# A change to a kernel

A Trainium2 kernel in raw Bass. Each change is traced through the code before it is run; then its result is given, and at the end why.

## The inputs

From the reference program:

~~~python
kernel_name = 'mk_gnn_preln_d2_gnn_r8_91cdb6'
~~~

The reference program's inputs, by name, type and shape:

~~~text
x: float32 [6250, 128]
src: int32 [206250]
dst: int32 [206250]
edge_attr_50: float32 [206250, 50]
edge_type_3: int32 [206250]
node_type_3: int32 [6250]
L0_gnn_emb_table: float32 [3, 128]
L0_gnn_W: float32 [3, 128, 128]
L0_gnn_att_src: float32 [3, 128]
L0_gnn_att_dst: float32 [3, 128]
L0_gnn_bias: float32 [3, 128]
L1_gnn_fW1: float32 [50, 128]
L1_gnn_fb1: float32 [128]
L1_gnn_fW2: float32 [128, 128]
L1_gnn_fb2: float32 [128]
L1_gnn_dW: float32 [128, 128]
L1_gnn_db: float32 [128]
L1_gnn_uW1: float32 [128, 128]
L1_gnn_ub1: float32 [128]
L1_gnn_uW2: float32 [128, 128]
L1_gnn_ub2: float32 [128]
~~~

## The kernel

This version passes the check below. Parts that the changes do not touch are left out, as marked.

~~~python
import numpy as np
import concourse.bass as bass
from concourse import mybir
from contextlib import ExitStack
N, D, NT, RBF = 6250, 128, 3, 50
E = 206250
P = 128
CH = 6
UE = CH * P
SL = 6
NU = -(-E // (UE * SL)) * SL
TURNS = NU // SL
UNITS = -(-E // UE)
REST = UNITS - (TURNS - 1) * SL
REST_CH = -(-(E - (UNITS - 1) * UE) // P)
# ... lines 16 to 18 left out
G = 7
TILES = -(-N // P)
GROUPS = TILES // G
GN = G * P
NP = TILES * P
NW = NP + W
# ... lines 25 to 32 left out
HALVES = ((0, 4), (4, G))
assert TILES % G == 0 and TQ <= P and GN // 2 <= 512
# ... lines 35 to 40 left out
class Held:
    def __init__(self, nc, ctx):
        sb = lambda name, shape, dt=fp32: ctx.enter_context(nc.sbuf_tensor(name, shape, dt))
# ... lines 44 to 60 left out
        self.first_x = self.plan[:, :, :].rearrange("p u c -> p (u c)")[:, 0:GN].rearrange("p (t f) -> p t f", t=G)
# ... lines 62 to 73 left out
def prepare(nc, h, a, acc, state, typ, table, project, sources):
    with ExitStack() as ctx:
        sb = lambda name, shape, dt=fp32: ctx.enter_context(nc.sbuf_tensor("pr_" + name, shape, dt))
        pb = lambda name, n=1024: ctx.enter_context(nc.psum_tensor("pr_" + name, [P, n], fp32))
        sem = lambda name: ctx.enter_context(nc.semaphore("pr_" + name))
# ... lines 79 to 86 left out
        nt_i = sb("nt_i", [PIECES, 2, GN], i32)
        nt1h = [sb(f"nt1h{s}", [PIECES, GN], bf16) for s in range(2)]
# ... lines 89 to 92 left out
        x_in, nt_in, out_done = ([sem(f"{k}{s}") for s in range(n)] for k, n in (("x_in", 3), ("nt_in", 2), ("out_done", 2)))
# ... lines 94 to 98 left out
        def part(k):
            a0, a1 = HALVES[k]
            return a0 * P, a1 * P
        def pieces(g):
            return enumerate(HALVES if g == GROUPS - 1 else ((0, G),), g + 1)
        @block.sync
        def _(sp):
            def types(g):
                sp.dma_start(nt_i[:, g % 2, :], a["node_type_3"][0:1, g * GN:(g + 1) * GN].to_broadcast([PIECES, GN])).then_inc(nt_in[g % 2], 16)
            def load_x(g):
                sp.dma_start(x[:, g, :, :], a["x"][g, :, :, :]).then_inc(x_in[g % 3], 16)
            def store(g):
                for n, (a0, a1) in pieces(g):
                    sp.wait_ge(s_feat, n)
                    sp.wait_ge(s_as, n)
                    sp.dma_start(table[g * GN + a0 * P:g * GN + a1 * P, :].rearrange("(t p) r -> p t r", p=P),
                                 rows[:, g % SLOTS, a0:a1, :]).then_inc(out_done[g > 0], 16)
# ... lines 116 to 149 left out
            sp.wait_ge(out_done[0], 16)
            sp.wait_ge(out_done[1], 16 * GROUPS)
        @block.gpsimd
        def _(pool):
# ... lines 154 to 161 left out
            for k, pad in enumerate((state[0:64, :, NP:NW], acc[:, :, NP:NW])):
# ... lines 163 to 178 left out
        def _(pe):
# ... lines 180 to 188 left out
            def turn(g):
                for n, (a0, a1) in pieces(g):
# ... lines 191 to 193 left out
                    for t in range(a0, a1):
                        last = nc.tensor.transpose(ps_x[:, t * P:(t + 1) * P], rows[:, g % SLOTS, t, 0:D], h.ident)
                    last.then_inc(s_turn, 1)
            def score_rows(g, k):
# ... lines 198 to 201 left out
                nc.tensor.matmul(ps_l[0:64, n0:n1], rows_w[:, :], acc[:, 0, g * GN + n0:g * GN + n1], start=True, stop=True).then_inc(s_row, 1)
            def back(g):
                if g:
                    pe.wait_ge(s_as, g)
                for k in range(2):
# ... lines 207 to 209 left out
                    for t in range(*HALVES[k]):
                        last = nc.tensor.transpose(ps_s[:, 8 * t:8 * t + 2 * NT], state[0:2 * NT, 0, g * GN + t * P:g * GN + (t + 1) * P],
# ... lines 212 to 238 left out
        def _(act):
            def targets(g):
                for k in range(2):
                    n0, n1 = part(k)
                    act.wait_ge(s_row, 2 * g + k + 1)
                    nc.scalar.copy(state[0:64, 0, g * GN + n0:g * GN + n1], ps_l[0:64, n0:n1]).then_inc(s_target, 1)
            def sources_of(g):
                for n, (a0, a1) in pieces(g):
                    act.wait_ge(s_back, n)
                    nc.scalar.copy(rows[:, g % SLOTS, a0:a1, D + 1:ROW],
                                   ps_s[:, 8 * a0:8 * a1].rearrange("p (t k) -> p t k", k=8)[:, :, NT:2 * NT]).then_inc(s_as, 1)
# ... lines 250 to 254 left out
            def normal(g):
                act.wait_ge(s_shift, g + 1)
                if g >= SLOTS:
                    act.wait_ge(out_done[0], 16)
# ... lines 259 to 276 left out
        def _(dve):
            def normalised(g):
                dve.wait_ge(s_relu, g + 1)
                dve.wait_ge(s_emb, g + 1)
                for n, (a0, a1) in pieces(g):
                    own = rows[:, g % SLOTS, a0:a1, 0:D]
                    nc.vector.tensor_tensor(own, own, ps_e[:, a0 * P:a1 * P].rearrange("p (t f) -> p t f", t=a1 - a0), ALU.add).then_inc(s_feat, 1)
            def turned(g):
                for n, (a0, a1) in pieces(g):
                    dve.wait_ge(s_turn, n)
                    nc.vector.tensor_copy(acc[:, 0, g * GN + a0 * P:g * GN + a1 * P], ps_x[:, a0 * P:a1 * P]).then_inc(s_xt, 1)
# ... lines 288 to 303 left out
            def split_embeddings():
# ... lines 305 to 315 left out
                for k in range(2):
                    dve.wait_ge(s_pieces, 5 + k)
                    nc.vector.scalar_tensor_tensor(out=piece[2][:, :], in0=piece[k][:, :], scalar=h.third[0:PIECES, k:k + 1], in1=piece[2][:, :],
                                                   op0=ALU.mult, op1=ALU.add).then_inc(s_pieces, 1)
            def weights():
# ... lines 321 to 324 left out
                nc.vector.tensor_tensor(rows_w[:, 32:32 + NT], rows_w[:, 0:NT], rows_w[:, NT:2 * NT], ALU.add).then_inc(s_score, 1)
# ... lines 326 to 334 left out
            def windows():
# ... lines 336 to 341 left out
                nc.vector.tensor_scalar(h.narrow[:, :], h.wide[:, :], -1.0, 1.0, ALU.mult, ALU.add)
                nc.vector.tensor_scalar(h.passes[:, :], h.wide[:, :], PASSES - 1.0, 1.0, ALU.mult, ALU.add).then_inc(s_steps, 1)
# ... lines 344 to 363 left out
def start_pass(nc, dve, h, r, steps, key_ready, begun, bank, typ=None, less_key=None):
# ... lines 365 to 370 left out
    link(nc.vector.tensor_scalar(base, h.ubase[:, :], h.narrow[:, :], h.sweep[:, :], ALU.mult, ALU.add))
    nc.vector.tensor_copy(h.base_i[:, :], base)
    link(nc.vector.tensor_tensor(rel, h.dst[:, :, :], base.unsqueeze(2).to_broadcast([P, NU, CH]), ALU.subtract))
    link(nc.vector.scalar_tensor_tensor(out=h.sweep[:, :], in0=h.wide[:, :], scalar=float(W), in1=h.sweep[:, :], op0=ALU.mult, op1=ALU.add))
    link(nc.vector.tensor_scalar(h.key[:, :, :], rel, -0.5, None, ALU.is_gt))
    link(nc.vector.scalar_tensor_tensor(out=h.key[:, :, :], in0=rel, scalar=W - 0.5, in1=h.key[:, :, :], op0=ALU.is_lt, op1=ALU.mult))
    if typ is not None:
        link(nc.vector.scalar_tensor_tensor(out=rel, in0=typ[:, :, :], scalar=float(W), in1=rel, op0=ALU.mult, op1=ALU.add))
    link(nc.vector.scalar_tensor_tensor(out=rel, in0=rel, scalar=1.0, in1=h.key[:, :, :], op0=ALU.add, op1=ALU.mult))
    if typ is None:
# ... lines 381 to 383 left out
    if less_key is not None:
        nc.vector.tensor_scalar(less_key, rel, -1.0, -STEP, ALU.add, ALU.mult).then_inc(key_ready, 1)
    else:
        nc.vector.tensor_scalar(h.key[:, :, :], rel, -1.0, None, ALU.add).then_inc(key_ready, 1)
    dve.wait_ge(key_ready, r + 1)
    dve.sem_inc(begun, 1)
def bases(nc, engine, h, first, count):
    return nc.values_load_multi_w_load_instructions(h.base_i[0:1, bass.ds(first, count)], engines=[engine],
                                                    min_val=0, max_val=N,
                                                    skip_runtime_bounds_check_because="a destination is a node, a padding edge's is N")[1]
def turns(eng, body):
    body(0, True, SL)
    with eng.Fori(1, TURNS - 1) as i:
# ... lines 397 to 403 left out
def slot(unit):
    return unit % SL
# ... lines 406 to 414 left out
def carry_turns(eng, body):
    body(0, True, SL, 0)
    with eng.Fori(1, SPAN) as i:
        body(i, False, SL, 0)
    with eng.Fori(1, CARRIED) as t, eng.Fori(0, SPAN) as j:
        body(SPAN * t + j, False, SL, t, j)
    with eng.Fori(SPAN * CARRIED, TURNS - 1) as i:
# ... lines 422 to 428 left out
class Carry:
# ... lines 430 to 440 left out
    def collect(self, nc, sp, table, b, q):
        todo = range(q * P // (SPAN * LOADS), (q + 1) * P // (SPAN * LOADS))
        for first in range(todo[0], todo[-1] + 1, 8):
            part = range(first, min(first + 8, todo[-1] + 1))
            rows = nc.values_load_multi_w_load_instructions(
                self.lists[:, b, part[0]:part[-1] + 1], engines=[mybir.EngineType.SP], min_val=0, max_val=N - 1,
                skip_runtime_bounds_check_because="a source is a node")[1]
            for p, row in zip(part, rows):
                sp.dma_start(self.stage[p:p + 1, b, :], table[bass.ds(row, 1), :]).then_inc(self.rows_in, 16)
def load_indices(nc, sp, a, h, idx, idx_in, gathered, landed, carry, table, xg, xg_free, ahead=lambda r, i, v: None):
# ... lines 451 to 458 left out
    def deliver(r, t, b):
        sp.wait_ge(carry.rows_in, 16 * P * (r * CARRIED + t))
        sp.sem_inc(carry.turn, 1)
        sp.wait_ge(xg_free, r * UNITS + SPAN * t * SL + CARRY_SLOT + 1)
# ... lines 463 to 478 left out
    with sp.Fori(0, passes) as r:
# ... lines 480 to 482 left out
        with sp.Fori(0, CARRIED // 2 - 1) as p:
# ... lines 484 to 498 left out
def gather_units(pool, passes, table, xg, width, idx, idx_in, gathered, xg_free, pool_turn, carry):
    with pool.Fori(0, passes) as r:
        def turn(i, first, count, carried=None):
            for s in range(count):
                if s % LOAD == 0:
                    pool.wait_ge(idx_in[s // LOAD], 16 * (r * TURNS + i + 1))
                pool.wait_ge(xg_free, r * UNITS + (XS if first else i * SL + s + 1))
                pool.sem_inc(pool_turn, 1)
                taken = carried is not None and s == CARRY_SLOT
# ... lines 508 to 511 left out
        with pool.Fori(1, SPAN) as i:
            turn(i, False, SL)
        with pool.Fori(1, SPANS - 1) as t:
            turn(SPAN * t, False, SL, t)
            with pool.Fori(1, SPAN) as j:
                turn(SPAN * t + j, False, SL)
        turn(SPAN * CARRIED, False, SL, CARRIED)
        with pool.Fori(SPAN * CARRIED + 1, TURNS - 1) as i:
# ... lines 520 to 523 left out
def attention_edges(nc, h, a, acc, state, typ, table, project, sources):
    with ExitStack() as ctx:
        sb = lambda name, shape, dt=fp32: ctx.enter_context(nc.sbuf_tensor("ae_" + name, shape, dt))
        pb = lambda name, n=512: ctx.enter_context(nc.psum_tensor("ae_" + name, [P, n], fp32))
        sem = lambda name: ctx.enter_context(nc.semaphore("ae_" + name))
# ... lines 529 to 542 left out
        ps_y = project.ring[:, 0:1024]
# ... lines 544 to 546 left out
        scores = ps_y[:, :].rearrange("p (h k) -> p h k", h=2)[:, :, 0:HALF]
# ... lines 548 to 578 left out
        def _(act):
            nc.scalar.copy(acc[:, 1:NT, 0:NP], acc[:, 0, 0:NP].unsqueeze(1).to_broadcast([P, NT - 1, NP]))
            with act.Fori(0, pass_count(act, h)) as r:
# ... lines 582 to 586 left out
                def copy_sums(n, fresh):
                    if not fresh:
# ... lines 589 to 594 left out
                def raw(n, s, fresh):
                    if not fresh:
# ... lines 597 to 607 left out
                def turn(i, first, count):
                    for s in range(count):
                        n = r * UNITS + i * SL + s + 1
# ... lines 611 to 623 left out
                n = (r + 1) * UNITS
                last, before = slot(UNITS - 1), slot(UNITS - 2)
# ... lines 626 to 637 left out
        def _(pe):
# ... lines 639 to 641 left out
            with pe.Fori(0, pass_count(pe, h)) as r:
                def sums(n, s, chunks, fresh, count=CH):
                    if 0 in chunks:
                        pe.wait_ge(s_e, n)
                        if not fresh:
                            pe.wait_ge(s_by_key, n - 1)
                    for c in chunks:
                        last = nc.tensor.matmul(ps_k[0:KEYS, 0:D + 1], by_chunk[s % 3][:, c, :], xg[:, s % XS, c, 0:D + 1], start=(c == 0), stop=(c == count - 1))
                    if count - 1 in chunks:
                        last.then_inc(s_sum, 1)
                def back(n, fresh):
                    pe.wait_ge(s_by_key, n)
                    if not fresh:
# ... lines 655 to 660 left out
                def targets(n, base, fresh):
                    if not fresh:
# ... lines 663 to 672 left out
                def turn(i, first, count):
                    base = bases(nc, mybir.EngineType.PE, h, i * SL, count)
                    for s in range(count):
                        n = r * UNITS + i * SL + s + 1
# ... lines 677 to 679 left out
                        if lag3:
                            sums(n - 3, s - 3, range(0, CH // 2), first and s == 3)
# ... lines 682 to 684 left out
                        if lag3:
                            sums(n - 3, s - 3, range(CH // 2, CH), False)
# ... lines 687 to 692 left out
                n = (r + 1) * UNITS
                last, before = slot(UNITS - 1), slot(UNITS - 2)
                highest_row(n - 1)
                sums(n - 2, slot(UNITS - 3), range(CH), False)
# ... lines 697 to 700 left out
                sums(n - 1, before, range(CH), False)
                maxima(n, last)
                back(n - 1, False)
                sums(n, last, range(REST_CH), False, REST_CH)
# ... lines 705 to 711 left out
        def _(dve):
# ... lines 713 to 716 left out
            with dve.Fori(0, pass_count(dve, h)) as r:
# ... lines 718 to 721 left out
                def score(n, s, i, carried, j):
# ... lines 723 to 727 left out
                    nc.vector.tensor_reduce(out=sc[:, s % 2, :], in_=pick[:, :, :], op=ALU.add, axis=AX.X).then_inc(s_score, 1)
                def mask(n, s):
                    dve.wait_ge(s_raw, n)
                    nc.vector.scalar_tensor_tensor(out=scores, in0=off[:, s % 2, :, :].rearrange("p (h c) k -> p h (c k)", h=2), scalar=-1.0,
                                                   in1=scores, op0=ALU.mult, op1=ALU.add).then_inc(s_masked, 1)
                def leaky(n, s):
                    dve.wait_ge(s_upper, n)
                    nc.vector.scalar_tensor_tensor(out=by_half[s % 3], in0=scores, scalar=SLOPE, in1=upper[:, :].rearrange("p (h k) -> p h k", h=2),
                                                   op0=ALU.mult, op1=ALU.add).then_inc(s_leaky, 1)
# ... lines 737 to 751 left out
                def subtract(n, s):
                    dve.wait_ge(s_less, n)
                    nc.vector.tensor_tensor(by_chunk[s % 3], by_chunk[s % 3], less_max[s % 2].unsqueeze(1).to_broadcast([P, CH, KEYS]),
                                            ALU.add).then_inc(s_sub, 1)
                def scale(n, s, base, fresh, final):
                    win = bass.ds(base, W)
                    dve.wait_ge(s_rescale, n)
                    if not fresh:
# ... lines 760 to 764 left out
                def add_sums(n, base, final):
# ... lines 766 to 769 left out
                    nc.vector.tensor_tensor(acc[:, :, win], acc[:, :, win], kv(ps_a[:, 0:KEYS]), ALU.add)
                    nc.vector.tensor_tensor(state[64:65, :, win], state[64:65, :, win], kv(ps_a[64:65, KEYS:2 * KEYS]), ALU.add).then_inc(s_den, 1)
                def step(n, s, i, unit, base, stages, fresh, carried=None, j=0, late=0):
# ... lines 773 to 784 left out
                    if rescaled:
                        scale(n - 3, s - 3, base(3), fresh and s == 3, late > 1)
# ... lines 787 to 792 left out
                def turn(i, first, count, carried, j=0):
                    back = 0 if first else 4
                    base = bases(nc, mybir.EngineType.DVE, h, i * SL - back, count - 2 + back)
                    for s in range(count):
                        step(r * UNITS + i * SL + s + 1, s, i, i * SL + s, lambda k: base[s + back - k],
# ... lines 798 to 801 left out
                base = bases(nc, mybir.EngineType.DVE, h, UNITS - 4, 4)
                for q in range(4):
                    step((r + 1) * UNITS + q + 1, slot(UNITS) + q, None, None, lambda k: base[q + 4 - k], range(q + 1, 5), False, late=q + 1)
                dve.wait_ge(s_den, (r + 1) * UNITS)
            dve.sem_inc(merged, 1)
            dve.wait_ge(project.loaded, 48)
            for t in range(1, NT):
                nc.vector.tensor_tensor(project.bias[:, 0, :], project.bias[:, 0, :], project.bias[:, t, :], ALU.add).then_inc(project.summed, 1)
                dve.wait_ge(project.summed, t)
PAIRS = ((0, 1), (2, 3), (4, 5), (6,))
class Project:
    def __init__(self, nc, ctx):
        sb = lambda name, shape: ctx.enter_context(nc.sbuf_tensor("pj_" + name, shape, fp32))
# ... lines 815 to 820 left out
        self.loaded, self.summed, self.first_in, self.firsts, self.pairs, self.moved, self.spread, self.raised = (
            ctx.enter_context(nc.semaphore("pj_" + k)) for k in "loaded summed first_in firsts pairs moved spread raised".split())
# ... lines 823 to 837 left out
    def first(self, nc, acc, g, half):
        for k in range(*HALVES[half]):
# ... lines 840 to 852 left out
def part_counts():
    order = [(k, 0) for k in range(G)]
    order += [(g * G + k, t) for g in range(GROUPS) for run in RUNS for t in range(1, NT) for k in run]
    return {part: n + 1 for n, part in enumerate(order)}
def finish_attention(nc, h, a, acc, table, y, project, sources):
    with ExitStack() as ctx:
        sb = lambda name, shape, dt=fp32: ctx.enter_context(nc.sbuf_tensor("fa_" + name, shape, dt))
        pb = lambda name: ctx.enter_context(nc.psum_tensor("fa_" + name, [P, 1024], fp32))
        sem = lambda name: ctx.enter_context(nc.semaphore("fa_" + name))
# ... lines 862 to 866 left out
        ht = sb("ht", [P, GN])
        ps_h, ps_m = pb("ps_h"), pb("ps_m")
        ps_den = ps_m[:, 0:NT * TILES].rearrange("p (t j) -> p t j", t=NT)
        x_in, stored = ([sem(f"{k}{s}") for s in range(n)] for k, n in (("x_in", GROUPS), ("stored", 2)))
        (s_den, s_inverted, db_in, epsilon, s_bias, s_xb, s_scaled, s_part, s_stats, s_var,
         s_dev, s_inv, s_shift, s_relu, s_late, s_y, s_turned, s_ht, s_hd, s_hdc) = (sem(k) for k in (
# ... lines 873 to 878 left out
        def _(sp):
            def load_x(g):
                sp.dma_start(rows(g), a["x"][g, :, :, :]).then_inc(x_in[g], 16)
            def store(g, a0=0, a1=G, late=0):
                sp.wait_ge(s_hdc, g + 1 + late)
                sp.dma_start(table[g * GN + a0 * P:g * GN + a1 * P, :].rearrange("(t p) r -> p t r", p=P), hd[:, g % 2, a0:a1, :]).then_inc(stored[g % 2], 16)
# ... lines 885 to 892 left out
            for n, k in enumerate((1, 0)):
                store(GROUPS - 1, *HALVES[k], n)
# ... lines 895 to 897 left out
        def _(pool):
            def add_bias(g):
# ... lines 900 to 903 left out
                for a0, a1 in HALVES:
                    nc.gpsimd.tensor_tensor(rows(g)[:, a0:a1, :], rows(g)[:, a0:a1, :],
                                            project.bias[:, 0, :].unsqueeze(1).to_broadcast([P, a1 - a0, D]),
                                            ALU.add).then_inc(s_bias if g else s_xb, 1)
            def add_scaled(g):
                for k, (a0, a1) in enumerate(HALVES):
                    pool.wait_ge(s_bias, 2 * g - 1 + k)
                    pool.wait_ge(s_scaled, 2 * g - 1 + k)
                    nc.gpsimd.tensor_tensor(rows(g)[:, a0:a1, :], rows(g)[:, a0:a1, :], scaled[:, g % 2, a0:a1, :], ALU.add).then_inc(s_xb, 1)
            def add_relu(g):
                pool.wait_ge(s_relu, 2 * g + 2)
                nc.gpsimd.tensor_tensor(y[:, g, :, :], rows(g), relu[:, g % 2, :, :], ALU.add).then_inc(s_y, 1)
# ... lines 916 to 927 left out
        def _(pe):
            def first(g, k):
                if g == 1:
                    pe.wait_ge(s_part, max(parts[j, 0] for j in range(*HALVES[k])))
# ... lines 932 to 938 left out
            def turn(g, k):
                a0, a1 = HALVES[k]
# ... lines 941 to 946 left out
                for j in range(a0, a1):
                    last = nc.tensor.transpose(ps_h[:, j * P:(j + 1) * P], relu[:, g % 2, j, :], h.ident)
                last.then_inc(s_turned, 1)
            def messages(g, halves=(0, 1)):
                for n, k in enumerate(halves):
# ... lines 952 to 956 left out
                    for j in range(*HALVES[k]):
# ... lines 958 to 986 left out
        def _(act):
            def scale_first(g, k):
# ... lines 989 to 992 left out
                for j in range(*HALVES[k]):
# ... lines 994 to 998 left out
            for g in range(GROUPS):
# ... lines 1000 to 1006 left out
                if g > 1:
                    act.wait_ge(s_y, g - 1)
                order = (0, 1) if g < GROUPS - 1 else (1, 0)
                for a0, a1 in HALVES[:2 if g < GROUPS - 1 else 1]:
                    for j in range(a0, a1):
                        last = nc.scalar.activation(relu[:, g % 2, j, :], rows(g)[:, j, :], ACT.Relu, bias=shift[:, j:j + 1], scale=inv[:, j:j + 1])
                    last.then_inc(s_relu, 1)
                for n, k in enumerate(order):
                    a0, a1 = HALVES[k]
# ... lines 1016 to 1018 left out
                    nc.scalar.copy(ht[:, a0 * P:a1 * P], ps_h[:, a0 * P:a1 * P]).then_inc(s_ht, 1)
        @block.vector
        def _(dve):
            def combine(g, run, kinds=range(1, NT)):
                for t in kinds:
                    for k in run:
                        j = g * G + k
                        half = 1 if k < HALVES[0][1] else 2
# ... lines 1027 to 1034 left out
                        nc.vector.scalar_tensor_tensor(out=rows(g)[:, k, :], in0=project.part(j, t), scalar=r[:, t, j:j + 1], in1=rows(g)[:, k, :],
                                                       op0=ALU.mult, op1=ALU.add).then_inc(s_part, 1)
            def store_messages(g):
# ... lines 1038 to 1040 left out
                nc.vector.tensor_tensor(hd[:, g % 2, :, :], ps_m[:, 0:GN].rearrange("p (t f) -> p t f", t=G),
                                        db[:, :].unsqueeze(1).to_broadcast([P, G, D]), ALU.add).then_inc(s_hdc, 1)
            def late_rows(g):
                a0, a1 = HALVES[1]
                dve.wait_ge(s_y, g - 1)
                dve.wait_ge(s_shift, g + 1)
                for j in range(a0, a1):
                    last = nc.vector.tensor_scalar(relu[:, g % 2, j, :], rows(g)[:, j, :], inv[:, j:j + 1], shift[:, j:j + 1], ALU.mult, ALU.add)
                last.then_inc(s_late, 1)
                dve.wait_ge(s_late, 1)
                nc.vector.tensor_scalar(relu[:, g % 2, a0:a1, :], relu[:, g % 2, a0:a1, :], 0.0, None, ALU.max).then_inc(s_late, 1)
            def late_messages(g):
                dve.wait_ge(stored[g % 2], 16 * (g // 2))
                for n, k in enumerate((1, 0)):
                    a0, a1 = HALVES[k]
                    dve.wait_ge(s_hd, 2 * g + n + 1)
                    nc.vector.tensor_tensor(hd[:, g % 2, a0:a1, :], ps_m[:, a0 * P:a1 * P].rearrange("p (t f) -> p t f", t=a1 - a0),
                                            db[:, :].unsqueeze(1).to_broadcast([P, a1 - a0, D]), ALU.add).then_inc(s_hdc, 1)
            def group(g):
                for run in RUNS:
                    for k in run:
                        dve.wait_ge(s_part, parts[g * G + k, NT - 1])
                        last = nc.vector.bn_stats(stats[:, k, :], rows(g)[:, k, :])
                last.then_inc(s_stats, 1)
                dve.wait_ge(s_stats, g + 1)
                for j in range(G):
                    last = nc.vector.bn_aggr(moments[:, j, :], stats[:, j, :])
                last.then_inc(s_var, 1)
                if g == 0:
                    nc.vector.reciprocal(r[:, :, 2 * G:TILES], ps_den[:, :, 2 * G:TILES]).then_inc(s_inverted, 1)
                    dve.wait_ge(db_in, 16)
                    dve.wait_ge(s_inverted, 2)
                if g + 1 < GROUPS:
                    combine(g + 1, RUNS[0])
                dve.wait_ge(s_dev, g + 1)
                nc.vector.reciprocal(inv[:, :], dev[:, :]).then_inc(s_inv, 1)
                dve.wait_ge(s_inv, g + 1)
                nc.vector.scalar_tensor_tensor(out=shift[:, :], in0=moments[:, :, 0], scalar=-1.0, in1=inv[:, :],
                                               op0=ALU.mult, op1=ALU.mult).then_inc(s_shift, 1)
                if g == GROUPS - 1:
                    late_rows(g)
                if g:
                    store_messages(g - 1)
                if g + 1 < GROUPS:
                    for run in RUNS[1:]:
                        combine(g + 1, run)
            nc.vector.memset(eps[:, :], EPS).then_inc(epsilon, 1)
            dve.wait_ge(s_den, 1)
            nc.vector.reciprocal(r[:, :, 0:2 * G], ps_den[:, :, 0:2 * G]).then_inc(s_inverted, 1)
            dve.wait_ge(s_inverted, 1)
            combine(0, range(G), (0,))
            for run in RUNS:
                combine(0, run)
            for g in range(GROUPS):
                group(g)
            g = GROUPS - 1
            late_messages(g)
            dve.wait_ge(s_relu, 2 * g + 1)
            dve.wait_ge(s_late, 2)
            nc.vector.tensor_tensor(y[:, g, :, :], rows(g), relu[:, g % 2, :, :], ALU.add)
def convolution_edges(nc, h, a, acc, update, table, sources, project, y, out):
    with ExitStack() as ctx:
        sb = lambda name, shape, dt=fp32: ctx.enter_context(nc.sbuf_tensor("ce_" + name, shape, dt))
        pb = lambda name, n=1024: ctx.enter_context(nc.psum_tensor("ce_" + name, [P, n], fp32))
        sem = lambda name: ctx.enter_context(nc.semaphore("ce_" + name))
        H = UE // 2
        fw1, fb1, fw2, fb2 = sb("fw1", [RBF, D]), sb("fb1", [D, 1]), sb("fw2", [D, D]), sb("fb2", [P, D])
        xg = sb("xg", [P, XS, CH, D])
        ea = sb("ea", [RBF, LOADS, LOAD * UE])
        hid = sb("hid", [P, 2, UE])
        msg = sb("msg", [P, 3, CH, D])
        hot = sb("hot", [P, 3, CH, W])
        ps_h, ring = pb("ps_h"), pb("ring", 3072)
        ps_a = [ring[:, 512 * b:512 * b + 512] for b in range(2)]
        ps_f = [ring[:, 2048:3072], ring[:, 1024:2048]]
        ps_u, ps_y = [ps_h, ring[:, 2048:3072]], [ring[:, 0:1024], ring[:, 1024:2048]]
        up_hid = sb("up_hid", [P, 2, GN])
        half = GN // 2
        sem_landed = sem("landed")
        gathered = [sem(f"gathered{s}") for s in range(XS)]
        ea_in = [sem(f"ea_in{v}") for v in range(LOADS)]
        carry = Carry(sb, lambda name: sem("c_" + name), D, project)
        (w_in, pool_turn, steps, key_ready, begun, cleared, s_hid, s_act, s_flt, s_bias, s_msg, s_sum, s_acc) = (
            sem("c_" + k) for k in "w_in pool_turn steps key_ready begun cleared hid act flt bias msg sum acc".split())
        merged, out_done, s_u, s_up_hid, s_v, s_up_bias, s_y = (sem("f_" + k) for k in "merged out_done u hid v bias y".split())
        block = ctx.enter_context(nc.Block())
        @block.sync
        def _(sp):
            sp.dma_start(fw1[:, :], a["L1_gnn_fW1"][:, :]).then_inc(w_in, 16)
            sp.dma_start(fb1[:, :], a["L1_gnn_fb1"].rearrange("(f o) -> f o", o=1)).then_inc(w_in, 16)
            sp.dma_start(fw2[:, :], a["L1_gnn_fW2"][:, :]).then_inc(w_in, 16)
            sp.dma_start(fb2[:, :], a["L1_gnn_fb2"].rearrange("(o f) -> o f", o=1).to_broadcast([P, D])).then_inc(w_in, 16)
            update.load(sp, a)
            def attributes(r, i, v):
                sp.wait_ge(s_hid, r * UNITS + (XS if isinstance(i, int) and i == 0 else (i - 1) * SL + LOAD * (v + 1) + XS))
# ... lines 1136 to 1146 stand in the diff
            with act.Fori(0, pass_count(act, h)) as r:
                def turn(i, first, count):
                    for s in range(count):
                        n, b = r * UNITS + i * SL + s + 1, s % 2
                        act.wait_ge(s_hid, n + XS)
                        if not (first and s < 2):
                            act.wait_ge(s_flt, n - 2)
                        nc.scalar.activation(hid[:, b, :].rearrange("p (k e) -> p k e", k=2), ps_h[:, :].rearrange("p (k e) -> p k e", k=2)[:, :, 0:H],
                                             ACT.Silu, bias=fb1[:, :]).then_inc(s_act, 1)
                turns(act, turn)
            def hidden(g, s, fresh):
                act.wait_ge(s_u, g + 1)
                if not fresh:
                    act.wait_ge(s_v, g - 1)
                nc.scalar.activation(up_hid[:, s, :].rearrange("p (k n) -> p k n", k=2), ps_u[s][:, :].rearrange("p (k n) -> p k n", k=2)[:, :, 0:half],
                                     ACT.Silu, bias=update.b1[:, :]).then_inc(s_up_hid, 1)
            act.wait_ge(update.loaded, 64)
            hidden(0, 0, True)
            hidden(1, 1, True)
            with act.Fori(0, (GROUPS - 3) // 2) as i:
                hidden(2 * i + 2, 0, False)
                hidden(2 * i + 3, 1, False)
            hidden(GROUPS - 1, 0, False)
        @block.gpsimd
        def _(pool):
            gather_units(pool, project.pool_passes, table, xg, D, sources.idx, sources.idx_in, gathered, s_msg, pool_turn, carry)
        @block.tensor
        def _(pe):
            pe.sem_inc(s_hid, XS)
            pe.wait_ge(w_in, 64)
            with pe.Fori(0, pass_count(pe, h)) as r:
                def filters(n, s, fresh):
                    b = s % 2
                    pe.wait_ge(s_act, n)
                    if not fresh:
                        pe.wait_ge(s_msg, n - 2 + XS)
                    elif b:
                        pe.wait_ge(key_ready, r + 1)
                    for c in range(CH):
                        last = nc.tensor.matmul(ps_f[b][:, c * D:(c + 1) * D], hid[:, b, c * P:(c + 1) * P], fw2[:, :], start=True, stop=True)
                    last.then_inc(s_flt, 1)
                def sums(n, s, fresh, count=CH):
                    if not fresh:
                        pe.wait_ge(s_acc, n - 2)
                    pe.wait_ge(s_msg, n + XS)
                    for c in range(count):
                        last = nc.tensor.matmul(ps_a[s % 2][:, 0:W], msg[:, s % 3, c, :], hot[:, s % 3, c, :], start=(c == 0), stop=(c == count - 1))
                    last.then_inc(s_sum, 1)
                def turn(i, first, count):
                    for s in range(count):
                        n = r * UNITS + i * SL + s + 1
                        if not (first and s < 1):
                            pe.wait_ge(s_act, n - 1)
                        if s % LOAD == 0:
                            pe.wait_ge(ea_in[s // LOAD], 16 * (r * TURNS + i + 1))
                        for k in range(2):
                            q = (2 * (s % LOAD) + k) * H
                            last = nc.tensor.matmul(ps_h[:, k * 512:k * 512 + H], fw1[:, :], ea[:, s // LOAD, q:q + H], start=True, stop=True)
                        last.then_inc(s_hid, 1)
                        if not (first and s < 1):
                            filters(n - 1, (s - 1) % SL, first and s < 3)
                        if not (first and s < 3):
                            sums(n - 3, (s - 3) % SL, first and s < 5)
# ... lines 1210 to 1221 stand in the diff
                                            acc[:, bass.ds(g * GN + k * half, half)], start=True, stop=True)
                last.then_inc(s_u, 1)
            def second_product(g, s, fresh):
                pe.wait_ge(s_up_hid, g + 1)
                if not fresh:
# ... lines 1227 to 1232 stand in the diff
            first_product(0, 0)
            for g in range(2):
                first_product(g + 1, 1 - g)
                second_product(g, g, True)
            with pe.Fori(0, (GROUPS - 3) // 2) as i:
# ... lines 1238 to 1244 stand in the diff
            nc.vector.memset(h.sweep[:, :], 0.0).then_inc(cleared, 1)
            nc.vector.memset(acc[:, :], 0.0).then_inc(cleared, 1)
            dve.wait_ge(cleared, 2)
            dve.wait_ge(w_in, 64)
            with dve.Fori(0, pass_count(dve, h)) as r:
                def one_hot(unit, s):
                    keys = h.key[:, bass.ds(unit, 1), :].rearrange("p o c -> p (o c)")
                    nc.vector.tensor_tensor(hot[:, s % 3, :, :], h.iota[:, 0:W].unsqueeze(1).to_broadcast([P, CH, W]),
                                            keys.unsqueeze(2).to_broadcast([P, CH, W]), ALU.is_equal)
                def messages(n, s, i, carried, j=0):
                    filt = ps_f[s % 2][:, 0:CH * D].rearrange("p (c f) -> p c f", c=CH)
                    dve.wait_ge(s_flt, n)
                    nc.vector.tensor_tensor(filt, filt, fb2[:, :].unsqueeze(1).to_broadcast([P, CH, D]), ALU.add).then_inc(s_bias, 1)
                    dve.wait_ge(s_bias, n)
                    carry.landed(dve, r, s, carried)
                    dve.wait_ge(gathered[s], landed_by(r, i, s, carried, j))
                    nc.vector.tensor_tensor(msg[:, s % 3, :, :], filt, xg[:, s % XS, :, :], ALU.mult).then_inc(s_msg, 1)
                def merge(n, s, base, fresh):
                    dve.wait_ge(s_sum, n)
                    if not fresh:
                        dve.wait_ge(s_acc, n - 1)
                    win = bass.ds(base, W)
                    nc.vector.tensor_tensor(acc[:, win], acc[:, win], ps_a[s % 2][:, 0:W], ALU.add).then_inc(s_acc, 1)
                def turn(i, first, count, carried, j=0):
                    back = 0 if first else 4
                    base = bases(nc, mybir.EngineType.DVE, h, i * SL - back, count - 4 + back)
                    for s in range(count):
                        n, v = r * UNITS + i * SL + s + 1, (s - 1) % SL
                        if not (first and s < 4):
                            merge(n - 4, (s - 4) % SL, base[s + back - 4], first and s == 4)
                        if not (first and s < 1):
                            one_hot(i * SL + s - 1, v)
                            messages(n - 1, v, i if s else i - 1, carried, j)
                start_pass(nc, dve, h, r, steps, key_ready, begun, ring)
                carry_turns(dve, turn)
                n = (r + 1) * UNITS
                base = bases(nc, mybir.EngineType.DVE, h, UNITS - 4, 4)
                merge(n - 3, slot(UNITS - 4), base[0], False)
                one_hot(UNITS - 1, slot(UNITS - 1))
                messages(n, slot(UNITS - 1), TURNS - 1, CARRIED)
                for k in range(1, 4):
                    merge(n - 3 + k, slot(UNITS - 4 + k), base[k], False)
                dve.wait_ge(s_acc, n)
            dve.sem_inc(merged, 1)
            dve.wait_ge(update.loaded, 64)
            def add_bias(g):
                of = y[:, bass.ds(g, 1), :, :].rearrange("p o t f -> p (o t) f")
                nc.vector.tensor_tensor(of, of, update.b2[:, :].unsqueeze(1).to_broadcast([P, G, D]), ALU.add).then_inc(s_up_bias, 1)
            def add_update(g, s):
                dve.wait_ge(s_v, g + 1)
                dve.wait_ge(s_up_bias, g + 1)
                of = y[:, bass.ds(g, 1), :, :].rearrange("p o t f -> p (o t f)")
                nc.vector.tensor_tensor(of, of, ps_y[s][:, 0:GN], ALU.add).then_inc(s_y, 1)
            add_bias(0)
            with dve.Fori(0, (GROUPS - 1) // 2) as i:
# ... lines 1300 to 1306 stand in the diff
        self.w1, self.b1, self.w2, self.b2 = sb("w1", [D, D]), sb("b1", [D, 1]), sb("w2", [D, D]), sb("b2", [P, D])
        self.loaded = ctx.enter_context(nc.semaphore("up_loaded"))
    def load(self, sp, a):
        sp.dma_start(self.w1[:, :], a["L1_gnn_uW1"][:, :]).then_inc(self.loaded, 16)
        sp.dma_start(self.b1[:, :], a["L1_gnn_ub1"].rearrange("(f o) -> f o", o=1)).then_inc(self.loaded, 16)
        sp.dma_start(self.w2[:, :], a["L1_gnn_uW2"][:, :]).then_inc(self.loaded, 16)
        sp.dma_start(self.b2[:, :], a["L1_gnn_ub2"].rearrange("(o f) -> o f", o=1).to_broadcast([P, D])).then_inc(self.loaded, 16)
def program(nc, a, out):
    table0 = nc.dram_tensor("table0", (NP, ROW), fp32).ap()
    table1 = nc.dram_tensor("table1", (NP, D), fp32).ap()
    with ExitStack() as ctx:
        h = Held(nc, ctx)
        sums = ctx.enter_context(nc.sbuf_tensor("sums", [P, NT, NW], fp32))
        project, attention_sources, sources = Project(nc, ctx), Sources(nc, ctx, "ae"), Sources(nc, ctx, "ce")
        with ExitStack() as banks:
            with nc.sbuf_tensor("state", [P, NT, NW], fp32) as state, nc.sbuf_tensor("typ", [P, NU, CH], bf16) as typ:
                prepare(nc, h, a, sums, state, typ, table0, project, attention_sources)
                project.ring = banks.enter_context(nc.psum_tensor("ring", [P, 2048], fp32))
                attention_edges(nc, h, a, sums, state, typ, table0, project, attention_sources)
            y = ctx.enter_context(nc.sbuf_tensor("y", [P, GROUPS, G, D], fp32))
            finish_attention(nc, h, a, sums, table1, y, project, sources)
        update = Update(nc, ctx)
        messages = sums[:, 0, :]
        convolution_edges(nc, h, a, messages, update, table1, sources, project, y, out)
def kernel(**inputs):
    import concourse.bacc as bacc
    from concourse.bass_utils import run_bass_kernel_spmd
    def padded(v, n, fill):
        return np.concatenate([v, np.full((n - v.shape[0],) + v.shape[1:], fill, v.dtype)])
    def by_unit(v, fill):
        return padded(np.asarray(v), EP, fill).reshape(NU, CH, P).transpose(0, 2, 1)
    given = {k: np.asarray(v) for k, v in inputs.items()}
    arrays = {k: given[k] for k in (
        "L0_gnn_W", "L0_gnn_bias", "L1_gnn_fW1", "L1_gnn_fb1", "L1_gnn_fW2", "L1_gnn_fb2",
        "L1_gnn_dW", "L1_gnn_db", "L1_gnn_uW1", "L1_gnn_ub1", "L1_gnn_uW2", "L1_gnn_ub2")}
    arrays["cst"], arrays["ones"] = constants(), np.ones((16, NT * NW // 16), np.float32)
    arrays["x"] = padded(given["x"], NP, 0).reshape(GROUPS, G, P, D).transpose(0, 2, 1, 3)
    arrays["node_type_3"] = padded(given["node_type_3"], NP, 0).reshape(1, NP)
    src = by_unit(given["src"], 0).reshape(NU // LOAD, LOAD, P, CH).transpose(0, 2, 1, 3)
    arrays["src"] = np.pad(src.reshape(NU // LOAD, 2, P // 2, LOAD * CH), ((0, 0), (0, 0), (0, 1), (0, 0)))
    carried = (SPAN * SL * np.arange(1, SPANS) + CARRY_SLOT) * CH + CH - 1
    arrays["src_rows"] = padded(given["src"], EP, 0).reshape(NU * CH, P)[np.append(carried, carried[0])]
    arrays["dst"] = by_unit(given["dst"], N).transpose(1, 0, 2)
    arrays["dst_by_unit"] = padded(given["dst"], EP, N).reshape(NU, UE)
    arrays["edge_type_3"] = by_unit(given["edge_type_3"], 0).transpose(1, 0, 2)
    attr = padded(given["edge_attr_50"], EP, 0).T.reshape(RBF // 10, 10, EP)
    arrays["edge_attr_50"] = np.pad(attr, ((0, 0), (0, 1), (0, 0)))
    arrays["emb"] = np.tile(given["L0_gnn_emb_table"], (3, 1))
    arrays["w_t"] = given["L0_gnn_W"].transpose(2, 0, 1)
    arrays["att"] = np.stack([given["L0_gnn_att_dst"], given["L0_gnn_att_src"]], 1).reshape(2 * NT, D).T
    nc = bacc.Bacc("TRN2", target_bir_lowering=False, num_devices=1)
    arrays = {"in_" + k: np.ascontiguousarray(v) for k, v in arrays.items()}
    a = {k[3:]: nc.dram_tensor(k, v.shape, mybir.dt.from_np(v.dtype), kind="ExternalInput").ap() for k, v in arrays.items()}
    out = nc.dram_tensor("out_x", (NP, D), fp32, kind="ExternalOutput").ap()
    program(nc, a, out)
    r = run_bass_kernel_spmd(nc, [arrays], core_ids=[0])
    return r.results[0]["out_x"][:N]
~~~

## The check

Each version is built for the chip and then run in the instruction-level simulator with its race detector on. The run must end, and the outputs must be finite and agree with the reference within bounds. A version can fail by a data race, a semaphore race, a deadlock, NaN or inf, wrong values, a read of memory that it has not written, or a refusal by the build. The simulator fills memory that was never written with NaN and refuses most reads of bytes that still belong to an earlier tile.

## Change 1, to the kernel above

~~~diff
--- before.py
+++ after.py
@@ -1136,11 +1136,15 @@
                 sp.dma_start(ea[:, v, :],
                              a["edge_attr_50"][:, 0:10, bass.ds((i * LOADS + v) * LOAD * UE, LOAD * UE)]).then_inc(ea_in[v], 16)
             load_indices(nc, sp, a, h, sources.idx, sources.idx_in, gathered, sem_landed, carry, table, xg, s_msg, attributes)
-            with sp.Fori(0, GROUPS) as g:
+            with sp.Fori(0, GROUPS - 1) as g:
                 sp.wait_ge(s_y, g + 1)
                 sp.dma_start(out[bass.ds(g * GN, GN), :].rearrange("(t p) f -> p t f", p=P),
                              y[:, bass.ds(g, 1), :, :].rearrange("p o t f -> p (o t) f")).then_inc(out_done, 16)
-            sp.wait_ge(out_done, 16 * GROUPS)
+            for k, (a0, a1) in enumerate(HALVES):
+                sp.wait_ge(s_y, GROUPS + k)
+                sp.dma_start(out[(GROUPS - 1) * GN + a0 * P:(GROUPS - 1) * GN + a1 * P, :].rearrange("(t p) f -> p t f", p=P),
+                             y[:, GROUPS - 1, a0:a1, :]).then_inc(out_done, 16)
+            sp.wait_ge(out_done, 16 * (GROUPS + 1))
         @block.scalar
         def _(act):
             act.wait_ge(w_in, 64)
@@ -1210,12 +1214,16 @@
                 turns(pe, turn)
                 n = (r + 1) * UNITS
                 filters(n, slot(UNITS - 1), False)
-                for k in (2, 1):
-                    sums(n - k, slot(UNITS - 1 - k), False)
+                def unused(columns):
+                    nc.tensor.matmul(ps_h[:, 0:columns], fw2[:, :], hid[:, slot(UNITS - 1) % 2, 0:columns], start=True, stop=True)
+                sums(n - 2, slot(UNITS - 3), False)
                 for k in range(2):
-                    nc.tensor.matmul(ps_h[:, k * 512:(k + 1) * 512], fw2[:, :], hid[:, slot(UNITS - 1) % 2, 0:512], start=True, stop=True)
+                    unused(512)
+                sums(n - 1, slot(UNITS - 2), False)
+                for k in range(3):
+                    unused(512)
                 sums(n, slot(UNITS - 1), False, REST_CH)
-                nc.tensor.matmul(ps_h[:, 0:512], fw2[:, :], hid[:, slot(UNITS - 1) % 2, 0:512], start=True, stop=True)
+                unused(256)
             def first_product(g, s):
                 for k in range(2):
                     last = nc.tensor.matmul(ps_u[s][:, k * 512:k * 512 + half], update.w1[:, :],
@@ -1227,6 +1235,8 @@
                     pe.wait_ge(s_y, g - 1)
                 for j in range(G):
                     last = nc.tensor.matmul(ps_y[s][:, j * P:(j + 1) * P], up_hid[:, s, j * P:(j + 1) * P], update.w2[:, :], start=True, stop=True)
+                    if fresh is None and j == HALVES[0][1] - 1:
+                        last.then_inc(s_v, 1)
                 last.then_inc(s_v, 1)
             pe.wait_ge(update.loaded, 64)
             pe.wait_ge(merged, 1)
@@ -1238,7 +1248,7 @@
                 for s in range(2):
                     first_product(2 * i + s + 3, 1 - s)
                     second_product(2 * i + s + 2, s, False)
-            second_product(GROUPS - 1, 0, False)
+            second_product(GROUPS - 1, 0, None)
         @block.vector
         def _(dve):
             dve.sem_inc(s_msg, XS)
@@ -1300,7 +1310,11 @@
                 for s in range(2):
                     add_bias(2 * i + s + 1)
                     add_update(2 * i + s, s)
-            add_update(GROUPS - 1, 0)
+            dve.wait_ge(s_up_bias, GROUPS)
+            for k, (a0, a1) in enumerate(HALVES):
+                dve.wait_ge(s_v, GROUPS + k)
+                nc.vector.tensor_tensor(y[:, GROUPS - 1, a0:a1, :], y[:, GROUPS - 1, a0:a1, :],
+                                        ps_y[0][:, a0 * P:a1 * P].rearrange("p (t f) -> p t f", t=a1 - a0), ALU.add).then_inc(s_y, 1)
 class Update:
     def __init__(self, nc, ctx):
         sb = lambda name, shape: ctx.enter_context(nc.sbuf_tensor("up_" + name, shape, fp32))
~~~

### Trace

1. Hunks in order.
 - Sync: `sp.Fori(0, GROUPS)` becomes `GROUPS - 1`. Two stores of `y[:, GROUPS - 1, a0:a1, :]` follow, waiting `s_y` at `GROUPS + k`. The final `out_done` wait becomes `16 * (GROUPS + 1)`.
 - PE pass tail: `unused(columns)` is new. The dummy matmuls into `ps_h` are spread as two of 512 after `sums(n - 2)`, three of 512 after `sums(n - 1)`, and one of 256 after `sums(n)`.
 - `second_product`: an extra `s_v` increment at `j == HALVES[0][1] - 1` when `fresh is None`.
 - The last call passes `None` instead of `False`.
 - DVE: `add_update(GROUPS - 1, 0)` becomes a wait on `s_up_bias` and two half adds, each waiting `s_v` and incrementing `s_y`.

2. Constants. N = 6250 gives TILES = 49, G = 7, GROUPS = 7, GN = 896, NP = 6272. UE = 768; E = 206250 gives UNITS = 269, NU = 270, TURNS = 45, REST = 5. The last unit, 268, has slot 4, so `slot(UNITS - 1) % 2` is 0. Units 267 and 266 have slots 3 and 2.

3. Output stores. The loop covers g = 0..5 and waits `s_y` 1..6. The tail waits 7, then 8. Destination rows are 5376..5888 and 5888..6272, which end exactly at NP. Each destination view is [P, 4, 128] or [P, 3, 128], and `y[:, 6, 0:4, :]` and `y[:, 6, 4:7, :]` have the same shapes. DMAs finished: 6 + 2 = 8, or 128 on `out_done`. The wait is 16 * 8 = 128, a full total, so two DMAs sharing the semaphore cannot satisfy it early. Counts agree.

4. Does `s_y` really reach 8? `add_bias(0)`, then the DVE loop with (GROUPS - 1) // 2 = 3 trips does `add_bias(2 * i + s + 1)` and `add_update(2 * i + s, s)`. Trip 0 updates groups 0 and 1, trip 1 groups 2 and 3, trip 2 groups 4 and 5. So `s_y` is 6 and `s_up_bias` is 7 after bias for groups 0..6. The new code waits `s_up_bias` at GROUPS = 7, which covers the bias write to group 6 before the read of `y`. The two adds bring `s_y` to 7 and 8, and all increments come from one engine in queue order. The first half's store, met at 7, reads tiles 0..3 only, while the second add writes tiles 4..6: disjoint bytes.

5. `s_v`. Groups 0 and 1 come from `second_product(g, g, True)`; the PE loop of (7 - 3) // 2 = 2 trips does groups 2, 3, 4, 5. That is 6 increments. In the last call j = 3 increments to 7, and j = 6, through the trailing `last.then_inc`, to 8. The two increments sit on different matmul instructions. DVE waits 7 and 8. Could another increment meet the 7? No; the first one after the sixth is the j = 3 matmul, and the Trainium skill's tensor engine page says matmuls start and complete in program order. ACT's `hidden` waits `s_v` at most at g - 1 = 5. Earlier `True` and `False` calls fail `fresh is None`, so they do not add an increment.

6. Does `None` lose the wait? `if not fresh` is true for None, so `pe.wait_ge(s_y, g - 1)` waits 5, which is the add of group 4. Group 4 used slot 0, that is `ps_y[0]`. The buffer is drained before group 6 writes it. The 5 is reached by DVE after `s_v` 5, which PE gave earlier, so there is no cycle.

7. Bank conflict in the last group? `ps_y[0]` is `ring[:, 0:1024]`. `ps_h` takes 1024 fp32 columns, two banks, and `ring` 3072, six banks: eight in all, so 512-column offsets are bank edges. Half 0 is tiles 0..3, columns 0..511, the ring's first bank. Half 1 is columns 512..895, the second. While DVE reads the first bank after j = 3, PE writes j = 4..6 only in the second. DVE touches the second only at `s_v` 8. The PSUM page's rule of one bank at a time holds. No PE instruction follows.

8. Operands of the new add: `in0` and `out` are the same SBUF view of `y` in fp32, `in1` is one PSUM view [P, t, 128] split from 512 or 384 columns. One PSUM input is legal for VectorE. In-place access is exact overlap, elementwise. HALVES and P are module names; `a0` and `a1` do not shadow `a`.

9. Pass tail: can the altered order deadlock? `sums(267, 2)` waits `s_acc` 265 and `s_msg` 267 + XS. In its last turn DVE does `merge(265)` and `messages(268)`; then `merge(266)`, `messages(269)`, merges 267, 268, 269. PE issued `sums(266)` in its last turn at s = 4, so `merge(266)` proceeds. `sums(268)` waits `s_acc` 266; `sums(269)` waits 267, which follows `sums(267)`. The order of the three sums is unchanged and the dummies have no waits. The sequence ends.

10. Are the dummies safe? They write `ps_h[:, 0:512]` or `0:256`, the first bank of `ps_h`, each at most one bank. `filters(n, ...)` just before waits `s_act` at n, so ACT has finished reading `ps_h` and writing `hid[:, 0]` for the last unit. The operand `hid[:, 0, 0:512]` is inside 768 written columns: the activation fills both 384-wide halves. `fw2` was awaited through `w_in`.

11. What about the next pass, where ACT at s = 0 overwrites `hid[:, 0]` without an `s_flt` wait (`first and s < 2`)? It waits `s_hid` at n + XS, incremented by a matmul issued after every dummy on the same queue; matmuls complete in order, so the dummies' reads are finished. The same wait orders ACT's read of `ps_h` after the dummies' writes. After the last pass, `first_product(0, 0)` writes `ps_h` from PE itself, and ACT waits `s_u`. `start_pass` scratches `ring`, which no dummy touches. Dummy results are never read: each later use starts with `start=True`.

12. Weighing. No fault was found in counts, banks, shapes or ordering. The riskiest new access is DVE's read of the first half of `ps_y[0]` while PE still writes tiles 4..6; it is closed by the 512-column split on a bank edge with `s_v` raised at j = 3. The second risk, dummies reading `hid` across passes, closes at `act.wait_ge(s_hid, n + XS)`. The forecast is that the version will pass.

Verdict before the run: it passes the check (chance of passing: 95 in 100).

### Result

The version passed the check. It also gave the right result on a Trainium2 chip.

## Why change 1 passed

A near version failed with a data race:

~~~text
RaceCondition: Single-core race (core 0)
READ(y) without proper synchronization with prior op WRITE(y) which is DVE instruction #5528, but this READ is only synchronized with DVE instructions through #5527.
Prior Instruction I-17576 : DVE TensorTensor out=[dt.float32@y_set:R[DVE_tmp_17583][[6272, 128], [1, 896]]] in=[dt.float32@y_set:R[DVE_tmp_17583][[6272, 128], [1, 896]], dt.float32@up_b2_set:[[128, 128], [0, 7], [1, 128]]] op=AluOpType.add  update:S[ce_f_bias]++1
[cut]
~~~

From that version to this one:

~~~diff
--- before.py
+++ after.py
@@ -1311,4 +1311,5 @@
                     add_bias(2 * i + s + 1)
                     add_update(2 * i + s, s)
+            dve.wait_ge(s_up_bias, GROUPS)
             for k, (a0, a1) in enumerate(HALVES):
                 dve.wait_ge(s_v, GROUPS + k)
~~~

The easiest place to break was the last group's bias. `add_bias(6)` writes `y[:, 6]` on VectorE, and the new half adds read `y[:, GROUPS - 1, a0:a1, :]` on the same engine. The removed `add_update(GROUPS - 1, 0)` carried its own `dve.wait_ge(s_up_bias, g + 1)`, which is 7 for that group. The new code keeps this as `dve.wait_ge(s_up_bias, GROUPS)`.

The near version differs only by that line. Its last bias wait is then the one in `add_update(5, 1)`, at 6, so the seventh bias add is not awaited. The message fits: the prior write is DVE #5528, an add of `up_b2` that updates `ce_f_bias`, and the read is synchronized only through #5527. The reader is cut off, so it is likely the first half add. `dve.wait_ge(s_v, GROUPS + k)` cannot help: PE's `second_product` never waits on `s_up_bias`, and its last call waits `s_y` only at 5, the add of group 4, which VectorE issues before `add_bias(6)`.

The rule that same-engine order is not enough comes from the message, and from the Trainium skill's VectorE page, which says the pipeline drain does not make a same-engine read-after-write safe. Whether the near version goes wrong on a chip is not run.

The other new overlap holds too: PE writes tiles 4 to 6 in the second bank while DVE reads tiles 0 to 3 in the first.

The trace in hindsight. Step 4 decided it: seven bias increments against `dve.wait_ge(s_up_bias, GROUPS)`, the line the near version lacks. Step 7 closed the bank question at the 512-column split. 

Recounted: `s_y` and `s_v` both reach 8, `out_done` reaches 16 * 8 = 128, and the tail sums 267, 268 and 269 wait `s_acc` 265, 266 and 267.

Step 9's last turn, with `n` from 265 to 269 in the first pass, rests on the left-out tails of `turns` and `carry_turns`. The run ended, which settles the deadlock doubt in the simulator, and no race was reported for the dummy matmuls. The version also gave the right result on the chip.

To carry over. When a call that carried its own waits is replaced by split inline instructions, check that each wait inside it is kept with the same count, including a wait on an earlier write by the same VectorE queue.
